# A change to a kernel

A Trainium2 kernel in raw Bass. Each change is traced through the code before it is run; then its result is given, and at the end why.

## The inputs

The reference program's inputs, by name, type and shape:

~~~text
L0_attn_x: float32 [8, 256, 128]
L0_attn_Wq: float32 [8, 128, 128]
L0_attn_bq: float32 [8, 128]
L0_attn_Wk: float32 [8, 128, 128]
L0_attn_bk: float32 [8, 128]
L0_attn_Wv: float32 [8, 128, 128]
L0_attn_bv: float32 [8, 128]
L0_attn_Wo: float32 [8, 128, 128]
L0_attn_bo: float32 [8, 128]
L0_attn_ln1_s: float32 [8, 128]
L0_attn_ln1_b: float32 [8, 128]
L0_attn_Wf1: float32 [8, 128, 512]
L0_attn_bf1: float32 [8, 512]
L0_attn_Wf2: float32 [8, 512, 128]
L0_attn_bf2: float32 [8, 128]
L0_attn_ln2_s: float32 [8, 128]
L0_attn_ln2_b: float32 [8, 128]
L0_ffn_router_w: float32 [128, 8]
L0_ffn_gate_w: float32 [8, 128, 128]
L0_ffn_up_w: float32 [8, 128, 128]
L0_ffn_down_w: float32 [8, 128, 128]
L0_ffn_shared_gate_w: float32 [128, 256]
L0_ffn_shared_up_w: float32 [128, 256]
L0_ffn_shared_down_w: float32 [256, 128]
L0_c: float32 [8, 128]
L0_wmod: float32 [128, 768]
~~~

## The kernel

This version passes the check below. Parts that the changes do not touch are left out, as marked.

~~~python
import math
from contextlib import ExitStack
import concourse.bass as bass
from concourse import mybir
ALU = mybir.AluOpType
ACT = mybir.ActivationFunctionType
F32 = mybir.dt.float32
BF16 = mybir.dt.bfloat16
AX_X = mybir.AxisListType.X
P = 128
NB, L, D = 8, 256, 128
LAYERS, F = 8, 512
E = 8
G = 512
CH = NB * L // G
HB = G // L
# ... lines 17 to 23 stand in the diff
                w_router, w_unit, ident_in, select_in, lower_in, out):
    with ExitStack() as ctx:
        def sb(name, shape, dt=F32):
            return ctx.enter_context(nc.sbuf_tensor(name, shape, dt))
        def sem(name):
            return ctx.enter_context(nc.semaphore(name))
        ident = sb("ident", [P, P])
        wqkv = sb("wqkv", [P, 3 * P])
        wo = sb("wo", [P, P])
        wf1 = sb("wf1", [P, F])
# ... lines 34 to 38 left out
        vbf2 = sb("vbf2", [P, 1])
        vln2 = sb("vln2", [P, 2])
        x0 = sb("x0", [P, CH, T, D])
        xs = [sb(f"xs{c}", [P, G]) for c in range(CH)]
        x2 = [sb(f"x2_{c}", [P, G]) for c in range(CH)]
        vt = [sb(f"vt{c}", [P, G]) for c in range(CH)]
        ek, eq = sb("ek", [P, G]), sb("eq", [P, G])
        mk, mq = sb("mk", [P, G]), sb("mq", [P, G])
        kk, qq, kv_full = sb("kk", [P, G]), sb("qq", [P, G]), sb("kv_full", [P, G])
        lden, dd = sb("lden", [P, G]), sb("dd", [P, G])
        rk_elu, rq_elu, kpos = sb("elu_k_fm", [P, G]), sb("elu_q_fm", [P, G]), sb("kpos", [P, HB])
        ksum, kvsum, rk = sb("ksum", [P, HB]), sb("kvsum", [P, HB]), sb("rk", [P, HB])
        ck, nck = sb("ck", [P, HB]), sb("nck", [P, HB])
# ... lines 52 to 62 stand in the diff
        wmod = sb("wmod", [P, 6 * D])
        mod = sb("mod", [P, 6, NB])
        m1 = sb("m1", [P, 2, NB])
        gt = sb("gt", [P, 2, NB])
        gsg, gab = sb("gsg", [P, 2, NB]), sb("gab", [P, 2, NB])
        wr = sb("wr", [P, E])
        wu = sb("wu", [P, U, 3, P])
        sel32, sel = sb("sel32", [3 * E, E * P]), sb("sel", [3 * E, E * P], BF16)
        lower = sb("lower", [P, E * E])
        zf = sb("zf", [P, G])
        hf = [sb(f"hf{c}", [P, G]) for c in range(CH)]
        mx, lg, ex = sb("mx", [P, T]), sb("lg", [P, T, E]), sb("ex", [P, T, E])
        sm, rsm = sb("sm", [P, T]), sb("rsm", [P, T])
        cmp_gt, cmp_eq = sb("cmp_gt", [P, T, E * E]), sb("cmp_eq", [P, T, E * E])
        cmp_lo, cmp_all = sb("cmp_lo", [P, T, E * E]), sb("cmp_all", [P, T, E * E])
        rank, comb, comb2 = sb("rank", [P, T, E]), sb("comb", [P, T, E]), sb("comb2", [P, T, E])
        res1, res2 = sb("res1", [P, T, E]), sb("res2", [P, T, E])
        cs = sb("cs", [P, T, 3, E], BF16)
        identb = sb("identb", [P, P], BF16)
        cst = [sb(f"cst{c}", [3 * E, G], BF16) for c in range(CH)]
        sg = [sb(f"sg{i}", [P, G]) for i in range(2)]
        su = [sb(f"su{i}", [P, G]) for i in range(2)]
        sc = [sb(f"sc{i}", [P, G]) for i in range(2)]
        yf = sb("yf", [P, G])
        ot = [sb(f"ot{i}", [P, T, D]) for i in range(2)]
# ... lines 88 to 93 stand in the diff
        consts_set = sem("consts_set")
        silu_c, mod_mm, mod_copied, mod_done = sem("silu_c"), sem("mod_mm"), sem("mod_copied"), sem("mod_done")
        ga_parts = sem("ga_parts")
        k_mm, q_mm, v_mm = sem("k_mm"), sem("q_mm"), sem("v_mm")
        ek_ready, eq_ready = sem("ek_ready"), sem("eq_ready")
        elu_k, elu_q, kpos_ready = sem("elu_k"), sem("elu_q"), sem("kpos_ready")
        mk_ready, k_ready, mq_ready, q_ready = sem("mk_ready"), sem("k_ready"), sem("mq_ready"), sem("q_ready")
        rk_ready, kv_ready, ck_ready, nck_ready = sem("rk_ready"), sem("kv_ready"), sem("ck_ready"), sem("nck_ready")
        lden_ready, dd_ready, v_ready = sem("lden_ready"), sem("dd_ready"), sem("v_ready")
        wo_mm, g1_ready, y1_ready = sem("wo_mm"), sem("g1_ready"), sem("y1_ready")
        ff1_mm, h_ready, ff2_mm, g2_ready, y2_ready = (sem("ff1_mm"), sem("h_ready"), sem("ff2_mm"),
                                                       sem("g2_ready"), sem("y2_ready"))
        x2_ready, x_ready = sem("x2_ready"), sem("x_ready")
        to_tm = {k: sem(f"to_tm{k}") for k in "BDF"}
        bn_done = {k: sem(f"bn_done{k}") for k in "IBDF"}
        agg_done = {k: sem(f"agg_done{k}") for k in "IBDF"}
        var_ready = {k: sem(f"var_ready{k}") for k in "IBDF"}
        rstd_ready = {k: sem(f"rstd_ready{k}") for k in "IBDF"}
# ... lines 112 to 119 stand in the diff
        sg_ready, su_ready, sc_ready = sem("sg_ready"), sem("su_ready"), sem("sc_ready")
# ... lines 121 to 126 stand in the diff
            return not isinstance(n, int) or 0 <= n < NI
        def wait(eng, s, value):
# ... lines 129 to 135 stand in the diff
            with eng.Fori(0, LAYERS - 1) as i:
# ... lines 137 to 144 stand in the diff
            sp.dma_start(ident[:], ident_in).then_inc(ld["const"], 16)
            for c in range(CH):
                sp.dma_start(x0[:, c, :, :].rearrange("p (h j) d -> p h j d", h=HB), x_rows[:, c]).then_inc(ld["x0"][c], 16)
            sp.dma_start(ct[:], c_t).then_inc(ld["mod"], 16)
            sp.dma_start(wmod[:], w_mod).then_inc(ld["mod"], 16)
            def layer_loads(l, first):
                if not first:
                    sp.wait_ge(v_mm, CH * l)
                sp.dma_start(wqkv[:], w_qkv[l]).then_inc(ld["wqkv"], 16)
# ... lines 154 to 194 left out
        MOE_LOADS = 16 * (3 + U)
        @block.tensor
        def _(pe):
            def transposes(out_bank, src, done):
                for j in range(T):
                    t = src[:, j, :] if len(src.shape) == 3 else src[:, j * P:(j + 1) * P]
                    mm = nc.tensor.transpose(out_bank[:, j * P:(j + 1) * P], t, ident[:])
                mm.then_inc(done, 1)
            pe.wait_ge(ld["const"], 16)
            pe.wait_ge(ld["mod"], 32)
            pe.wait_ge(silu_c, 1)
            for m in range(6):
                mm = nc.tensor.matmul(ps_y[:, m * NB:(m + 1) * NB], wmod[:, m * D:(m + 1) * D], sct[:],
                                      start=True, stop=True)
            mm.then_inc(mod_mm, 1)
# ... lines 210 to 216 stand in the diff
                    if c == 0:
                        pe.wait_ge(ld["wqkv"], 4 * a + 16)
                    if has(a - 3):
                        pe.wait_ge(h_ready, 4 * (a - 3) + 4)
                    elif has(a - 1):
                        pe.wait_ge(elu_k, a)
                    nc.tensor.matmul(ps_k[:], wqkv[:, 0:P], xs[c][:], start=True, stop=True).then_inc(k_mm, 1)
                    if has(a - 1):
                        pe.wait_ge(elu_q, a)
# ... lines 226 to 251 left out
                def ff2(j):
# ... lines 253 to 255 left out
                    mm = nc.tensor.matmul(ps_f0[:], wf2[:, j, :], hid[:, j, :], start=(j == 0), stop=(j == FJ - 1))
# ... lines 257 to 262 left out
                if has(b):
                    pe.wait_ge(v_ready, b + 1)
                    if (c - 1) % CH == 0:
                        pe.wait_ge(ld["wo"], 4 * b + 16)
                    wait(pe, x2_ready, b)
                    if isinstance(b, int) and b == 0:
                        pe.wait_ge(x_ready, CH)
                    nc.tensor.matmul(ps_b[:], wo[:], vt[(c - 1) % CH][:], start=True, stop=True).then_inc(wo_mm, 1)
# ... lines 271 to 276 stand in the diff
                    pe.wait_ge(y1_ready, b + 1)
                    transposes(ps_b, y1, to_tm["B"])
                if has(d):
                    pe.wait_ge(normed["D"], d + 1)
                    transposes(ps_d, xh["D"], to_fm["D"])
                if has(f):
# ... lines 283 to 315 stand in the diff
                if u == 0 and c:
# ... lines 317 to 351 stand in the diff
            nc.scalar.activation(sct[:], ct[:], ACT.Silu).then_inc(silu_c, 1)
            act.wait_ge(mod_done, 1)
            for c in range(CH):
                act.wait_ge(to_fm["I"], c + 1)
                for h in range(HB):
                    b = c * HB + h
                    ev = nc.scalar.activation(half(xs[c], h), half([ps_f0, ps_f1, ps_b, ps_d][c], h), ACT.Identity,
# ... lines 359 to 365 stand in the diff
                    if (c - 3) % CH == 0:
                        act.wait_ge(ld["vbf2"], 4 * d + 16)
                    nc.scalar.activation(g2[:], ps_f0[:], ACT.Gelu_apprx_tanh, bias=vbf2[:, 0:1]).then_inc(g2_ready, 1)
                if has(a) or has(b):
                    nc.scalar.preload_act_table_set(LN_SET)
                if has(b):
                    act.wait_ge(q_ready, b + 1)
                    act.wait_ge(k_ready, b + 1)
                    for h in range(HB):
                        ln = nc.scalar.activation(half(lden, h), half(qq, h), ACT.Ln,
                                                  bias=c_eps[:, 0:1], scale=ksum[:, h:h + 1])
                    ln.then_inc(lden_ready, 1)
                    act.wait_ge(lden_ready, b + 1)
                    nc.scalar.activation(dd[:], lden[:], ACT.Exp, bias=c_lneps[:, 0:1], scale=-1.0).then_inc(dd_ready, 1)
                if has(a):
                    act.wait_ge(k_mm, a + 1)
                    if c == 0:
                        act.wait_ge(ld["va"], 4 * a + 16)
                    nc.scalar.activation(ek[:], ps_k[:], ACT.Exp, bias=va[:, 0:1]).then_inc(ek_ready, 1)
                    act.wait_ge(q_mm, a + 1)
                    nc.scalar.activation(eq[:], ps_q[:], ACT.Exp, bias=va[:, 1:2]).then_inc(eq_ready, 1)
                for j in range(FJ):
                    if has(f):
                        act.wait_ge(ff1_mm, 4 * f + j + 1)
                        if j == 0 and (c - 2) % CH == 0:
                            act.wait_ge(ld["vbf1"], 4 * f + 16)
                        nc.scalar.activation(hid[:, j, :], ps_ff[j][:], ACT.Gelu_apprx_tanh,
                                             bias=vbf1[:, j:j + 1]).then_inc(h_ready, 1)
                    if j == 0 and has(b):
                        act.wait_ge(wo_mm, b + 1)
# ... lines 396 to 401 stand in the diff
                            act.wait_ge(ld["vln2"], 4 * d + 16)
# ... lines 403 to 425 stand in the diff
            nc.gpsimd.memset(c_half[:], -0.5).then_inc(consts_set, 1)
            nc.gpsimd.memset(c_eps[:], EPS_Z).then_inc(consts_set, 1)
            nc.gpsimd.memset(c_lneps[:], math.log(EPS_Z)).then_inc(consts_set, 1)
# ... lines 429 to 435 stand in the diff
                a, b, d = s, s - 1, s - 3
                if has(d):
                    pool.wait_ge(g2_ready, d + 1)
                    nc.gpsimd.tensor_tensor(y2[:], g2[:], x2[(c - 3) % CH][:], ALU.add).then_inc(y2_ready, 1)
                    rstd("D", d)
                if has(b):
                    pool.wait_ge(g1_ready, b + 1)
                    nc.gpsimd.tensor_tensor(y1[:], g1[:], xs[(c - 1) % CH][:], ALU.add).then_inc(y1_ready, 1)
                if has(a):
                    pool.wait_ge(elu_q, a + 1)
                    nc.gpsimd.tensor_tensor(qq[:], rq_elu[:], ones[:], ALU.add).then_inc(q_ready, 1)
# ... lines 447 to 477 stand in the diff
                return ps[:].rearrange("p (t d) -> p t d", t=T)
            dve.wait_ge(mod_mm, 1)
            nc.vector.tensor_copy(mod[:].rearrange("p m b -> p (m b)"), ps_y[:, 0:6 * NB]).then_inc(mod_copied, 1)
            dve.wait_ge(mod_copied, 1)
            for i, (cc, gg) in enumerate(((1, 2), (4, 5))):
                nc.vector.tensor_scalar(m1[:, i, :], mod[:, cc, :], 1.0, None, ALU.add).then_inc(ga_parts, 1)
                nc.vector.tensor_scalar(gsg[:, i, :], mod[:, gg, :], 0.0, 2.0, ALU.is_ge, ALU.mult).then_inc(ga_parts, 1)
                nc.vector.scalar_tensor_tensor(out=gab[:, i, :], in0=mod[:, gg, :], scalar=-1.0, in1=mod[:, gg, :],
                                               op0=ALU.mult, op1=ALU.max).then_inc(ga_parts, 1)
# ... lines 487 to 489 left out
            nc.vector.scalar_tensor_tensor(out=gt[:], in0=gsg[:], scalar=-1.0, in1=gab[:],
                                           op0=ALU.add, op1=ALU.mult).then_inc(mod_done, 1)
            for c in range(CH):
                dve.wait_ge(ld["x0"][c], 16)
                stats("I", c, x0[:, c], EPS_MOD)
# ... lines 495 to 501 stand in the diff
                    if (c - 2) % CH == 0:
                        dve.wait_ge(ld["vln1"], 4 * f + 16)
                    nc.vector.tensor_scalar(x2[(c - 2) % CH][:], ps_b[:], vln1[:, 0:1], vln1[:, 1:2],
                                            ALU.mult, ALU.add).then_inc(x2_ready, 1)
# ... lines 506 to 511 stand in the diff
                    for h in range(HB):
                        vv = nc.vector.tensor_scalar(half(vt[(c - 1) % CH], h), half(dd, h), nck[:, h:h + 1],
                                                     ck[:, h:h + 1], ALU.mult, ALU.add)
                    vv.then_inc(v_ready, 1)
                if has(a):
                    if c == 0:
                        dve.wait_ge(ld["va"], 16 * l + 16)
                    dve.wait_ge(ek_ready, a + 1)
                    nc.vector.tensor_scalar(mk[:], ek[:], 1.0, -1.0, ALU.min, ALU.add).then_inc(mk_ready, 1)
# ... lines 521 to 524 left out
                    normalize("D", d, tiles(ps_d))
# ... lines 526 to 540 left out
                    stats("B", b, tiles(ps_b), EPS_LN)
                if has(a):
# ... lines 543 to 547 left out
                    kv.then_inc(kv_ready, 1)
                    dve.wait_ge(kpos_ready, a + 1)
                    nc.vector.reciprocal(rk[:], kpos[:]).then_inc(rk_ready, 1)
                if has(b):
                    normalize("B", b, tiles(ps_b))
                if has(a):
                    dve.wait_ge(kv_ready, a + 1)
                    dve.wait_ge(rk_ready, a + 1)
                    nc.vector.tensor_tensor(ck[:], kvsum[:], rk[:], ALU.mult).then_inc(ck_ready, 1)
# ... lines 557 to 640 stand in the diff
    from concourse.bass_utils import run_bass_kernel_spmd
    def w(name):
        return np.asarray(inputs[name])
    def stack(*names):
        return np.ascontiguousarray(np.stack([w(n) for n in names], axis=-1))
    select = np.zeros((3, E, E, P), np.float32)
# ... lines 647 to 658 stand in the diff
        "w_o": w("L0_attn_Wo"),
        "w_f1": w("L0_attn_Wf1"),
        "w_f2": w("L0_attn_Wf2").reshape(LAYERS, FJ, P, D).transpose(0, 2, 1, 3),
        "v_a": stack("L0_attn_bk", "L0_attn_bq", "L0_attn_bv"),
        "v_bo": stack("L0_attn_bo"),
        "v_ln1": stack("L0_attn_ln1_s", "L0_attn_ln1_b"),
        "v_bf1": w("L0_attn_bf1").reshape(LAYERS, FJ, P).transpose(0, 2, 1),
# ... lines 666 to 678 left out
    result = nc.dram_tensor("out_0", (NB * L, D), F32, kind="ExternalOutput").ap()
# ... lines 680 to 682 left out
~~~

## The check

Each version is built for the chip and then run in the instruction-level simulator with its race detector on. The run must end, and the outputs must be finite and agree with the reference within bounds. A version can fail by a data race, a semaphore race, a deadlock, NaN or inf, wrong values, a read of memory that it has not written, or a refusal by the build. The simulator fills memory that was never written with NaN and refuses most reads of bytes that still belong to an earlier tile.

## Change 1, to the kernel above

~~~diff
--- before.py
+++ after.py
@@ -17,7 +17,8 @@
 T = G // P
 FJ = F // P
 NI = LAYERS * CH
-U = E + 2
+SHARED = 2
+U = SHARED + E
 EPS_LN, EPS_Z, EPS_MOD = 1e-6, 1e-6, 1e-5
 LN_SET = "natural_log_exp_and_others"
 def adaln_block(nc, x, w_qkv, w_o, w_f1, w_f2, v_a, v_bo, v_ln1, v_bf1, v_bf2, v_ln2, c_t, w_mod,
@@ -52,11 +53,12 @@
         g1, y1, g2, y2 = sb("g1", [P, G]), sb("y1", [P, G]), sb("g2", [P, G]), sb("y2", [P, G])
         hid = sb("hid", [P, FJ, G])
         xh = {k: sb(f"xh{k}", [P, T, D]) for k in "IBDF"}
-        st = {k: sb(f"st{k}", [P, T, 6]) for k in "IBDF"}
-        dif, mn, sq, dif2, mean = ({k: sb(f"{name}{k}", [P, T]) for k in "IBDF"}
+        rows = ["I", "B", "D", "F0", "F1"]
+        st = {k: sb(f"st{k}", [P, T, 6]) for k in rows}
+        dif, mn, sq, dif2, mean = ({k: sb(f"{name}{k}", [P, T]) for k in rows}
                                    for name in ("dif", "mn", "sq", "dif2", "mean"))
-        ve = {k: sb(f"ve{k}", [P, T]) for k in "IBDF"}
-        rs = {k: sb(f"rs{k}", [P, T]) for k in "IBDF"}
+        ve = {k: sb(f"ve{k}", [P, T]) for k in rows}
+        rs = {k: sb(f"rs{k}", [P, T]) for k in rows}
         ones = sb("ones", [P, G])
         c_eps, c_lneps, c_half = sb("c_eps", [P, 1]), sb("c_lneps", [P, 1]), sb("c_half", [P, T])
         ct, sct = sb("ct", [P, NB]), sb("sct", [P, NB])
@@ -88,6 +90,7 @@
         bank = [ctx.enter_context(nc.psum_tensor(f"bank{i}", [P, G], F32)) for i in range(8)]
         ps_k, ps_q, ps_v, ps_f0, ps_f1, ps_b, ps_d, ps_y = bank
         ps_ff = [ps_f0, ps_f1, ps_y, ps_k]
+        gate_bank, up_bank = [ps_k, ps_f1], [ps_b, ps_f0]
         ld = {k: sem(f"ld_{k}") for k in ("const", "mod", "moe", "wqkv", "va", "wo", "vbo", "vln1",
                                           "wf1", "vbf1", "wf2", "vbf2", "vln2")}
         ld["x0"] = [sem(f"ld_x0_{c}") for c in range(CH)]
@@ -112,8 +115,7 @@
         normed = {k: sem(f"normed{k}") for k in "IBDF"}
         to_fm = {k: sem(f"to_fm{k}") for k in "IBDF"}
         zf_ready, x_new, hf_ready = sem("zf_ready"), sem("x_new"), sem("hf_ready")
-        moe_consts, score_mm, mx_ready, lg_ready, ex_ready = (sem("moe_consts"), sem("score_mm"), sem("mx_ready"),
-                                                              sem("lg_ready"), sem("ex_ready"))
+        moe_consts, score_mm, lg_ready, ex_ready = (sem("moe_consts"), sem("score_mm"),                                                               sem("lg_ready"), sem("ex_ready"))
         rt = sem("rt")
         cs_ready, cst_mm, cst_ready = sem("cs_ready"), sem("cst_mm"), sem("cst_ready")
         gate_mm, up_mm, bc_mm, down_mm = sem("gate_mm"), sem("up_mm"), sem("bc_mm"), sem("down_mm")
@@ -121,6 +123,8 @@
         yf_ready, out_tm, ot_ready, stored = sem("yf_ready"), sem("out_tm"), sem("ot_ready"), [sem(f"stored{i}") for i in range(2)]
         x_rows = x.rearrange("(c h p j) d -> p c h j d", c=CH, h=HB, p=P)
         out_rows = out.rearrange("(c h p j) d -> p c h j d", c=CH, h=HB, p=P)
+        def buf(k, n):
+            return f"F{n % 2}" if k == "F" else k
         def half(ap, h):
             return ap[:, h * L:(h + 1) * L]
         def has(n):
@@ -129,7 +133,7 @@
             if not isinstance(value, int) or value > 0:
                 eng.wait_ge(s, value)
         def routed(i):
-            return i // U * E + min(i % U, E)
+            return i // U * E + max(i % U - SHARED, 0)
         def slots(eng, one_slot):
             for s in range(CH - 1):
                 one_slot(s, s % CH, s // CH)
@@ -137,8 +141,7 @@
                 for j in range(CH):
                     s = CH - 1 + j
                     one_slot(i * CH + s, s % CH, i + s // CH)
-            for s in range(NI - 1, NI + CH - 1):
-                one_slot(s, s % CH, s // CH)
+            one_slot(NI - 1, CH - 1, LAYERS - 1)
         block = ctx.enter_context(nc.Block())
         @block.sync
         def _(sp):
@@ -210,7 +213,7 @@
             for c in range(CH):
                 pe.wait_ge(normed["I"], c + 1)
                 transposes([ps_f0, ps_f1, ps_b, ps_d][c], xh["I"], to_fm["I"])
-            def slot(s, c, l):
+            def slot(s, c, l, between=None):
                 a, b, f, d = s, s - 1, s - 2, s - 3
                 if has(a):
                     pe.wait_ge(x_ready, a + 1)
@@ -271,6 +274,8 @@
                 if has(f):
                     ff2(0)
                     ff1(3)
+                if between:
+                    between()
                 if has(f):
                     ff2(1)
                 if has(b):
@@ -283,33 +288,46 @@
                     ff2(2)
                     ff2(3)
             slots(pe, slot)
-            def prep(c):
+            last = NI - 1
+            def zf_to_tm(c):
                 pe.wait_ge(zf_ready, c + 1)
+                if c == 0:
+                    pe.wait_ge(elu_q, NI)
+                if c:
+                    pe.wait_ge(x_new, c)
+                if c >= 2:
+                    pe.wait_ge(lg_ready, c - 1)
+                transposes(ps_q, zf, to_tm["F"])
+            def norm_to_fm(c):
+                pe.wait_ge(normed["F"], c + 1)
+                pe.wait_ge(kv_ready, NI)
                 if c:
                     pe.wait_ge(hf_ready, c)
-                transposes(ps_b, zf, to_tm["F"])
-                pe.wait_ge(normed["F"], c + 1)
-                transposes(ps_b, xh["F"], to_fm["F"])
+                if c >= 2:
+                    pe.wait_ge(cst_ready, c - 1)
+                transposes(ps_v, xh["F"], to_fm["F"])
+            def scores(c):
                 pe.wait_ge(hf_ready, c + 1)
+                pe.wait_ge(x_new, min(c + 2, CH))
+                if c:
+                    pe.wait_ge(lg_ready, c)
+                for j in range(T):
+                    mm = nc.tensor.matmul(ps_q[:, j * E:(j + 1) * E], hf[c][:, j * P:(j + 1) * P], wr[:],
+                                          start=True, stop=True)
+                mm.then_inc(score_mm, 1)
+            def weights_to_fm(c):
+                pe.wait_ge(cs_ready, c + 1)
+                pe.wait_ge(hf_ready, min(c + 2, CH))
                 if c:
                     pe.wait_ge(cst_ready, c)
-                for j in range(T):
-                    mm = nc.tensor.matmul(ps_d[:, j * E:(j + 1) * E], hf[c][:, j * P:(j + 1) * P], wr[:],
-                                          start=True, stop=True)
-                mm.then_inc(score_mm, 1)
-                pe.wait_ge(cs_ready, c + 1)
-                psb = ps_d[:].bitcast(BF16)
+                psb = ps_v[:].bitcast(BF16)
                 for j in range(T):
                     mm = nc.tensor.transpose(psb[0:3 * E, j * P:(j + 1) * P],
                                              cs[:, j, :, :].rearrange("p a e -> p (a e)"), identb[:])
                 mm.then_inc(cst_mm, 1)
-            pe.wait_ge(ld["moe"], MOE_LOADS)
-            pe.wait_ge(moe_consts, 2)
-            for c in range(CH):
-                prep(c)
             def down(i):
                 c, u = divmod(i, U)
-                if u < E:
+                if u >= SHARED:
                     pe.wait_ge(sc_ready, routed(i) + 1)
                 else:
                     pe.wait_ge(su_ready, i + 1)
@@ -317,35 +335,77 @@
                     pe.wait_ge(yf_ready, HB * c)
                 mm = nc.tensor.matmul(ps_y[:], wu[:, u, 2, :], sc[i % 2][:], start=(u == 0), stop=(u == U - 1))
                 mm.then_inc(down_mm, 1)
-            def finish(c):
+            def result_to_tm(c):
                 pe.wait_ge(yf_ready, HB * (c + 1))
+                pe.wait_ge(lg_ready, CH)
                 if c:
                     pe.wait_ge(ot_ready, c)
-                transposes(ps_b, yf, out_tm)
-            gb = [ps_k, ps_q]
-            ub = [ps_v, ps_f0]
+                transposes(ps_q, yf, out_tm)
+            zf_to_tm(0)
+            slot(NI, 0, LAYERS)
+            zf_to_tm(1)
+            slot(NI + 1, 1, LAYERS, lambda: norm_to_fm(0))
+            pe.wait_ge(ld["moe"], MOE_LOADS)
+            scores(0)
+            pe.wait_ge(h_ready, FJ * NI)
+            pe.wait_ge(x2_ready, NI)
             for i in range(CH * U):
                 c, u = divmod(i, U)
+                if i == 0:
+                    zf_to_tm(2)
+                if i == 1:
+                    pe.wait_ge(y2_ready, NI)
+                    pe.wait_ge(x_ready, last + CH)
+                    transposes(ps_d, y2, to_tm["D"])
+                    norm_to_fm(1)
+                if i == 2:
+                    pe.wait_ge(moe_consts, 2)
+                    weights_to_fm(0)
+                if i == 3:
+                    scores(1)
+                if i == 4:
+                    norm_to_fm(2)
+                if i == 6:
+                    zf_to_tm(3)
+                if i == 7:
+                    weights_to_fm(1)
+                if i == 8:
+                    scores(2)
+                if i == 9:
+                    norm_to_fm(3)
+                if i == 10:
+                    scores(3)
+                if i == 12:
+                    weights_to_fm(2)
+                if i == 15:
+                    weights_to_fm(3)
                 if u == 0:
                     pe.wait_ge(hf_ready, c + 1)
+                if i == 1:
+                    pe.wait_ge(g2_ready, NI)
                 if i >= 2:
                     pe.wait_ge(sg_ready, i - 1)
-                nc.tensor.matmul(gb[i % 2][:], wu[:, u, 0, :], hf[c][:], start=True, stop=True).then_inc(gate_mm, 1)
+                nc.tensor.matmul(gate_bank[i % 2][:], wu[:, u, 0, :], hf[c][:], start=True, stop=True).then_inc(gate_mm, 1)
                 if i >= 2:
                     pe.wait_ge(su_ready, i - 1)
-                nc.tensor.matmul(ub[i % 2][:], wu[:, u, 1, :], hf[c][:], start=True, stop=True).then_inc(up_mm, 1)
-                if u < E:
-                    if u == 0:
-                        pe.wait_ge(cst_ready, c + 1)
-                    if i:
-                        pe.wait_ge(sc_ready, routed(i))
-                    nc.tensor.matmul(ps_f1[:], sel[:, u * P:(u + 1) * P], cst[c][:], start=True, stop=True).then_inc(bc_mm, 1)
+                nc.tensor.matmul(up_bank[i % 2][:], wu[:, u, 1, :], hf[c][:], start=True, stop=True).then_inc(up_mm, 1)
                 if i:
                     down(i - 1)
-                if u == 1 and c:
-                    finish(c - 1)
+                if i == 2:
+                    pe.wait_ge(normed["D"], NI)
+                    transposes(ps_d, xh["D"], to_fm["D"])
+                    pe.wait_ge(x_ready, NI + CH)
+                if u >= SHARED:
+                    if u == SHARED:
+                        pe.wait_ge(cst_ready, c + 1)
+                    if routed(i):
+                        pe.wait_ge(sc_ready, routed(i))
+                    e = u - SHARED
+                    nc.tensor.matmul(ps_d[:], sel[:, e * P:(e + 1) * P], cst[c][:], start=True, stop=True).then_inc(bc_mm, 1)
+                if u == 3 and c:
+                    result_to_tm(c - 1)
             down(CH * U - 1)
-            finish(CH - 1)
+            result_to_tm(CH - 1)
         @block.scalar
         def _(act):
             act.wait_ge(ld["mod"], 32)
@@ -359,7 +419,7 @@
                                               bias=mod[:, 0, b:b + 1], scale=m1[:, 0, b:b + 1])
                 ev.then_inc(x_ready, 1)
             act.wait_ge(consts_set, 4)
-            def slot(s, c, l):
+            def slot(s, c, l, between=None):
                 a, b, f, d = s, s - 1, s - 2, s - 3
                 if has(d):
                     act.wait_ge(ff2_mm, d + 1)
@@ -396,6 +456,8 @@
                         if (c - 1) % CH == 0:
                             act.wait_ge(ld["vbo"], 4 * b + 16)
                         nc.scalar.activation(g1[:], ps_b[:], ACT.Gelu_apprx_tanh, bias=vbo[:, 0:1]).then_inc(g1_ready, 1)
+                    if j == 1 and between:
+                        between()
                     if j == 3 and has(d):
                         act.wait_ge(to_fm["D"], d + 1)
                         if (c - 3) % CH == 0:
@@ -403,23 +465,50 @@
                         nc.scalar.activation(xs[(c - 3) % CH][:], ps_d[:], ACT.Identity,
                                              bias=vln2[:, 1:2], scale=vln2[:, 0:1]).then_inc(x_ready, 1)
             slots(act, slot)
-            for c in range(CH):
+            def second_norm(c):
                 act.wait_ge(to_fm["F"], c + 1)
                 for h in range(HB):
                     b = c * HB + h
-                    ev = nc.scalar.activation(half(hf[c], h), half(ps_b, h), ACT.Identity,
+                    ev = nc.scalar.activation(half(hf[c], h), half(ps_v, h), ACT.Identity,
                                               bias=mod[:, 3, b:b + 1], scale=m1[:, 1, b:b + 1])
                 ev.then_inc(hf_ready, 1)
+            def exponentials(c):
                 act.wait_ge(lg_ready, c + 1)
                 nc.scalar.activation(ex[:], lg[:], ACT.Exp).then_inc(ex_ready, 1)
+            def weights(c):
                 act.wait_ge(cst_mm, c + 1)
-                nc.scalar.activation(cst[c][:], ps_d[:].bitcast(BF16)[0:3 * E, 0:G], ACT.Copy).then_inc(cst_ready, 1)
-            gb = [ps_k, ps_q]
+                nc.scalar.activation(cst[c][:], ps_v[:].bitcast(BF16)[0:3 * E, 0:G], ACT.Copy).then_inc(cst_ready, 1)
+            slot(NI, 0, LAYERS)
+            slot(NI + 1, 1, LAYERS, lambda: second_norm(0))
+            act.wait_ge(ff2_mm, NI)
+            nc.scalar.activation(g2[:], ps_f0[:], ACT.Gelu_apprx_tanh, bias=vbf2[:, 0:1]).then_inc(g2_ready, 1)
+            exponentials(0)
             for i in range(CH * U):
+                if i == 1:
+                    second_norm(1)
+                if i == 2:
+                    weights(0)
+                if i == 3:
+                    act.wait_ge(to_fm["D"], NI)
+                    nc.scalar.activation(xs[CH - 1][:], ps_d[:], ACT.Identity,
+                                         bias=vln2[:, 1:2], scale=vln2[:, 0:1]).then_inc(x_ready, 1)
+                if i == 4:
+                    exponentials(1)
+                    second_norm(2)
+                if i == 7:
+                    weights(1)
+                if i == 9:
+                    exponentials(2)
+                    second_norm(3)
+                if i == 12:
+                    exponentials(3)
+                    weights(2)
+                if i == 15:
+                    weights(3)
                 act.wait_ge(gate_mm, i + 1)
                 if i >= 2:
                     act.wait_ge(su_ready, i - 1)
-                nc.scalar.activation(sg[i % 2][:], gb[i % 2][:], ACT.Silu).then_inc(sg_ready, 1)
+                nc.scalar.activation(sg[i % 2][:], gate_bank[i % 2][:], ACT.Silu).then_inc(sg_ready, 1)
         @block.gpsimd
         def _(pool):
             nc.gpsimd.memset(ones[:], 1.0).then_inc(consts_set, 1)
@@ -429,7 +518,7 @@
             pool.wait_ge(consts_set, 4)
             def rstd(k, n):
                 pool.wait_ge(var_ready[k], n + 1)
-                nc.gpsimd.tensor_tensor(rs[k][:], ve[k][:], c_half[:], ALU.pow).then_inc(rstd_ready[k], 1)
+                nc.gpsimd.tensor_tensor(rs[buf(k, n)][:], ve[buf(k, n)][:], c_half[:], ALU.pow).then_inc(rstd_ready[k], 1)
             for c in range(CH):
                 rstd("I", c)
             def slot(s, c, l):
@@ -447,31 +536,38 @@
                 if has(b):
                     rstd("B", b)
             slots(pool, slot)
-            for c in range(CH):
-                rstd("F", c)
+            slot(NI, 0, LAYERS)
+            rstd("F", 0)
+            slot(NI + 1, 1, LAYERS)
+            rstd("F", 1)
+            slot(NI + 2, 2, LAYERS)
+            rstd("F", 2)
+            rstd("F", 3)
         @block.vector
         def _(dve):
             def stats(k, n, src, eps):
+                q = buf(k, n)
                 for j in range(T):
-                    bn = nc.vector.bn_stats(st[k][:, j, :], src[:, j, :])
+                    bn = nc.vector.bn_stats(st[q][:, j, :], src[:, j, :])
                 bn.then_inc(bn_done[k], 1)
                 dve.wait_ge(bn_done[k], n + 1)
-                s_even, s_odd = st[k][:, :, 1:3], st[k][:, :, 4:6]
-                nc.vector.tensor_tensor(dif[k][:], s_even[:, :, 0], s_odd[:, :, 0], ALU.subtract)
-                nc.vector.tensor_tensor(mn[k][:], s_even[:, :, 0], s_odd[:, :, 0], ALU.add)
-                nc.vector.scalar_tensor_tensor(out=sq[k][:], in0=s_even[:, :, 1], scalar=D * eps, in1=s_odd[:, :, 1],
+                s_even, s_odd = st[q][:, :, 1:3], st[q][:, :, 4:6]
+                nc.vector.tensor_tensor(dif[q][:], s_even[:, :, 0], s_odd[:, :, 0], ALU.subtract)
+                nc.vector.tensor_tensor(mn[q][:], s_even[:, :, 0], s_odd[:, :, 0], ALU.add)
+                nc.vector.scalar_tensor_tensor(out=sq[q][:], in0=s_even[:, :, 1], scalar=D * eps, in1=s_odd[:, :, 1],
                                                op0=ALU.add, op1=ALU.add).then_inc(agg_done[k], 1)
                 dve.wait_ge(agg_done[k], 2 * n + 1)
-                nc.vector.scalar_tensor_tensor(out=dif2[k][:], in0=dif[k][:], scalar=0.25, in1=dif[k][:],
+                nc.vector.scalar_tensor_tensor(out=dif2[q][:], in0=dif[q][:], scalar=0.25, in1=dif[q][:],
                                                op0=ALU.mult, op1=ALU.mult)
-                nc.vector.tensor_scalar(mean[k][:], mn[k][:], 0.5, None, ALU.mult).then_inc(agg_done[k], 1)
+                nc.vector.tensor_scalar(mean[q][:], mn[q][:], 0.5, None, ALU.mult).then_inc(agg_done[k], 1)
                 dve.wait_ge(agg_done[k], 2 * n + 2)
-                nc.vector.scalar_tensor_tensor(out=ve[k][:], in0=sq[k][:], scalar=1.0 / D, in1=dif2[k][:],
+                nc.vector.scalar_tensor_tensor(out=ve[q][:], in0=sq[q][:], scalar=1.0 / D, in1=dif2[q][:],
                                                op0=ALU.mult, op1=ALU.add).then_inc(var_ready[k], 1)
             def normalize(k, n, src):
+                q = buf(k, n)
                 dve.wait_ge(rstd_ready[k], n + 1)
                 for j in range(T):
-                    ap = nc.vector.tensor_scalar(xh[k][:, j, :], src[:, j, :], mean[k][:, j:j + 1], rs[k][:, j:j + 1],
+                    ap = nc.vector.tensor_scalar(xh[k][:, j, :], src[:, j, :], mean[q][:, j:j + 1], rs[q][:, j:j + 1],
                                                  ALU.subtract, ALU.mult)
                 ap.then_inc(normed[k], 1)
             def tiles(ps):
@@ -495,7 +591,7 @@
                 if c:
                     dve.wait_ge(to_fm["I"], c)
                 normalize("I", c, x0[:, c])
-            def slot(s, c, l):
+            def slot(s, c, l, between=None):
                 a, b, f, d = s, s - 1, s - 2, s - 3
                 if has(f):
                     dve.wait_ge(to_fm["B"], f + 1)
@@ -506,6 +602,8 @@
                 if has(d):
                     dve.wait_ge(to_tm["D"], d + 1)
                     stats("D", d, tiles(ps_d), EPS_LN)
+                if between:
+                    between()
                 if has(b):
                     dve.wait_ge(nck_ready, b + 1)
                     dve.wait_ge(dd_ready, b + 1)
@@ -557,84 +655,135 @@
                     dve.wait_ge(ck_ready, a + 1)
                     nc.vector.tensor_scalar(nck[:], ck[:], -1.0, None, ALU.mult).then_inc(nck_ready, 1)
             slots(dve, slot)
+            STEPS = 12
             def step(n, op):
                 op.then_inc(rt, 1)
                 dve.wait_ge(rt, n)
-            dve.wait_ge(ld["moe"], MOE_LOADS)
-            nc.vector.tensor_copy(sel[:], sel32[:]).then_inc(moe_consts, 1)
-            nc.vector.tensor_copy(identb[:], ident[:]).then_inc(moe_consts, 1)
-            STEPS = 13
-            for c in range(CH):
+            def scaled(c):
                 dve.wait_ge(x_ready, NI + c + 1)
                 for h in range(HB):
                     b = c * HB + h
                     z = nc.vector.tensor_scalar(half(zf, h), half(xs[c], h), gt[:, 0, b:b + 1], None, ALU.mult)
                 z.then_inc(zf_ready, 1)
+            def residual(c):
                 dve.wait_ge(to_tm["F"], c + 1)
-                nc.vector.tensor_tensor(x0[:, c], tiles(ps_b), x0[:, c], ALU.add).then_inc(x_new, 1)
+                nc.vector.tensor_tensor(x0[:, c], tiles(ps_q), x0[:, c], ALU.add).then_inc(x_new, 1)
                 dve.wait_ge(x_new, c + 1)
                 stats("F", c, x0[:, c], EPS_MOD)
+            def second_norm(c):
+                if c:
+                    dve.wait_ge(to_fm["F"], c)
                 normalize("F", c, x0[:, c])
+            own = lg[:].unsqueeze(3).to_broadcast([P, T, E, E])
+            other = lg[:].unsqueeze(2).to_broadcast([P, T, E, E])
+            low = lower[:].rearrange("p (a b) -> p a b", a=E).unsqueeze(1).to_broadcast([P, T, E, E])
+            def v4(t):
+                return t[:].rearrange("p t (a b) -> p t a b", a=E)
+            def route_scores(c):
+                n = STEPS * c
                 dve.wait_ge(score_mm, c + 1)
-                n = STEPS * c
-                sc3 = ps_d[:, 0:T * E].rearrange("p (t e) -> p t e", t=T)
-                nc.vector.tensor_reduce(mx[:], sc3, AX_X, ALU.max).then_inc(mx_ready, 1)
-                dve.wait_ge(mx_ready, c + 1)
-                nc.vector.tensor_tensor(lg[:], sc3, mx[:].unsqueeze(2).to_broadcast([P, T, E]),
+                score = ps_q[:, 0:T * E].rearrange("p (t e) -> p t e", t=T)
+                step(n + 1, nc.vector.tensor_reduce(mx[:], score, AX_X, ALU.max))
+                nc.vector.tensor_tensor(lg[:], score, mx[:].unsqueeze(2).to_broadcast([P, T, E]),
                                         ALU.subtract).then_inc(lg_ready, 1)
                 dve.wait_ge(lg_ready, c + 1)
-                own = lg[:].unsqueeze(3).to_broadcast([P, T, E, E])
-                other = lg[:].unsqueeze(2).to_broadcast([P, T, E, E])
-                low = lower[:].rearrange("p (a b) -> p a b", a=E).unsqueeze(1).to_broadcast([P, T, E, E])
-                def v4(t):
-                    return t[:].rearrange("p t (a b) -> p t a b", a=E)
-                step(n + 1, nc.vector.tensor_tensor(v4(cmp_gt), other, own, ALU.is_gt))
+                nc.vector.tensor_tensor(v4(cmp_gt), other, own, ALU.is_gt)
                 step(n + 2, nc.vector.tensor_tensor(v4(cmp_eq), other, own, ALU.is_equal))
+            def route_ranks(c):
+                n = STEPS * c
                 step(n + 3, nc.vector.tensor_tensor(v4(cmp_lo), v4(cmp_eq), low, ALU.mult))
                 step(n + 4, nc.vector.tensor_tensor(cmp_all[:], cmp_gt[:], cmp_lo[:], ALU.add))
                 step(n + 5, nc.vector.tensor_reduce(rank[:], v4(cmp_all), AX_X, ALU.add))
                 dve.wait_ge(ex_ready, c + 1)
                 step(n + 6, nc.vector.tensor_reduce(sm[:], ex[:], AX_X, ALU.add))
-                step(n + 7, nc.vector.reciprocal(rsm[:], sm[:]))
-                step(n + 8, nc.vector.scalar_tensor_tensor(out=comb[:], in0=rank[:], scalar=1.5, in1=ex[:],
+                nc.vector.reciprocal(rsm[:], sm[:])
+                step(n + 7, nc.vector.scalar_tensor_tensor(out=comb[:], in0=rank[:], scalar=1.5, in1=ex[:],
                                                            op0=ALU.is_lt, op1=ALU.mult))
-                step(n + 9, nc.vector.tensor_tensor(comb2[:], comb[:], rsm[:].unsqueeze(2).to_broadcast([P, T, E]),
+            def route_weights(c):
+                n = STEPS * c
+                step(n + 8, nc.vector.tensor_tensor(comb2[:], comb[:], rsm[:].unsqueeze(2).to_broadcast([P, T, E]),
                                                     ALU.mult))
                 if c:
                     dve.wait_ge(cst_mm, c)
-                step(n + 10, nc.vector.tensor_copy(cs[:, :, 0, :], comb2[:]))
-                step(n + 11, nc.vector.tensor_tensor(res1[:], comb2[:], cs[:, :, 0, :], ALU.subtract))
-                step(n + 12, nc.vector.tensor_copy(cs[:, :, 1, :], res1[:]))
-                step(n + 13, nc.vector.tensor_tensor(res2[:], res1[:], cs[:, :, 1, :], ALU.subtract))
+                step(n + 9, nc.vector.tensor_copy(cs[:, :, 0, :], comb2[:]))
+                step(n + 10, nc.vector.tensor_tensor(res1[:], comb2[:], cs[:, :, 0, :], ALU.subtract))
+                step(n + 11, nc.vector.tensor_copy(cs[:, :, 1, :], res1[:]))
+                step(n + 12, nc.vector.tensor_tensor(res2[:], res1[:], cs[:, :, 1, :], ALU.subtract))
                 nc.vector.tensor_copy(cs[:, :, 2, :], res2[:]).then_inc(cs_ready, 1)
-            def finish(c):
+            def result(c):
                 dve.wait_ge(out_tm, c + 1)
                 if c >= 2:
                     dve.wait_ge(stored[c % 2], 16 * (c // 2))
-                nc.vector.tensor_tensor(ot[c % 2][:], tiles(ps_b), x0[:, c], ALU.add).then_inc(ot_ready, 1)
-            ub = [ps_v, ps_f0]
+                nc.vector.tensor_tensor(ot[c % 2][:], tiles(ps_q), x0[:, c], ALU.add).then_inc(ot_ready, 1)
+            scaled(0)
+            slot(NI, 0, LAYERS)
+            residual(0)
+            scaled(1)
+            def between():
+                residual(1)
+                second_norm(0)
+            slot(NI + 1, 1, LAYERS, between)
+            dve.wait_ge(ld["moe"], MOE_LOADS)
+            nc.vector.tensor_copy(sel[:], sel32[:]).then_inc(moe_consts, 1)
+            nc.vector.tensor_copy(identb[:], ident[:]).then_inc(moe_consts, 1)
+            route_scores(0)
+            scaled(2)
+            second_norm(1)
+            route_ranks(0)
+            route_weights(0)
             for i in range(CH * U):
                 c, u = divmod(i, U)
+                if i == 0:
+                    residual(2)
+                if i == 1:
+                    dve.wait_ge(to_tm["D"], NI)
+                    stats("D", NI - 1, tiles(ps_d), EPS_LN)
+                if i == 2:
+                    normalize("D", NI - 1, tiles(ps_d))
+                    second_norm(2)
+                if i == 3:
+                    route_scores(1)
+                if i == 4:
+                    route_ranks(1)
+                    scaled(3)
+                if i == 5:
+                    route_weights(1)
+                if i == 6:
+                    residual(3)
+                if i == 7:
+                    second_norm(3)
+                if i == 8:
+                    route_scores(2)
+                if i == 9:
+                    route_ranks(2)
+                if i == 10:
+                    route_weights(2)
+                if i == 11:
+                    route_scores(3)
+                if i == 12:
+                    route_ranks(3)
+                if i == 13:
+                    route_weights(3)
                 dve.wait_ge(sg_ready, i + 1)
                 dve.wait_ge(up_mm, i + 1)
                 if i >= 2:
                     dve.wait_ge(down_mm, i - 1)
-                if u < E:
-                    nc.vector.tensor_tensor(su[i % 2][:], ub[i % 2][:], sg[i % 2][:], ALU.mult).then_inc(su_ready, 1)
+                if u >= SHARED:
+                    nc.vector.tensor_tensor(su[i % 2][:], up_bank[i % 2][:], sg[i % 2][:], ALU.mult).then_inc(su_ready, 1)
                     dve.wait_ge(su_ready, i + 1)
                     dve.wait_ge(bc_mm, routed(i) + 1)
-                    nc.vector.tensor_tensor(sc[i % 2][:], ps_f1[:], su[i % 2][:], ALU.mult).then_inc(sc_ready, 1)
+                    nc.vector.tensor_tensor(sc[i % 2][:], ps_d[:], su[i % 2][:], ALU.mult).then_inc(sc_ready, 1)
                 else:
-                    nc.vector.tensor_tensor(sc[i % 2][:], ub[i % 2][:], sg[i % 2][:], ALU.mult).then_inc(su_ready, 1)
-                if u == 2 and c:
-                    finish(c - 1)
+                    nc.vector.tensor_tensor(sc[i % 2][:], up_bank[i % 2][:], sg[i % 2][:], ALU.mult).then_inc(su_ready, 1)
+                if u == 4 and c:
+                    result(c - 1)
                 if u == U - 1:
                     dve.wait_ge(down_mm, i + 1)
                     for h in range(HB):
                         b = c * HB + h
                         nc.vector.tensor_scalar(half(yf, h), half(ps_y, h), gt[:, 1, b:b + 1], None,
                                                 ALU.mult).then_inc(yf_ready, 1)
-            finish(CH - 1)
+            result(CH - 1)
 def kernel(**inputs):
     import numpy as np
     import concourse.bacc as bacc
@@ -647,12 +796,12 @@
     for e in range(E):
         select[:, e, e, :] = 1.0
     lower = np.broadcast_to(np.tril(np.ones((E, E), np.float32), -1).reshape(1, E * E), (P, E * E))
-    sg = w("L0_ffn_shared_gate_w").reshape(D, 2, P).transpose(0, 1, 2)
+    sg = w("L0_ffn_shared_gate_w").reshape(D, 2, P)
     su = w("L0_ffn_shared_up_w").reshape(D, 2, P)
     sd = w("L0_ffn_shared_down_w").reshape(2, P, D).transpose(1, 0, 2)
-    gates = np.concatenate([w("L0_ffn_gate_w").transpose(1, 0, 2), sg], axis=1)
-    ups = np.concatenate([w("L0_ffn_up_w").transpose(1, 0, 2), su], axis=1)
-    downs = np.concatenate([w("L0_ffn_down_w").transpose(1, 0, 2), sd], axis=1)
+    gates = np.concatenate([sg, w("L0_ffn_gate_w").transpose(1, 0, 2)], axis=1)
+    ups = np.concatenate([su, w("L0_ffn_up_w").transpose(1, 0, 2)], axis=1)
+    downs = np.concatenate([sd, w("L0_ffn_down_w").transpose(1, 0, 2)], axis=1)
     arrays = {
         "x": w("L0_attn_x").reshape(NB * L, D),
         "w_qkv": np.concatenate([w("L0_attn_Wk"), w("L0_attn_Wq"), w("L0_attn_Wv")], axis=2),
~~~

### Trace

1. Hunks in order.
- `SHARED = 2`, and U stays 10.
- `rows` gives the statistics tiles `st, dif, mn, sq, dif2, mean, ve, rs` an F0 and an F1.
- `gate_bank` is [ps_k, ps_f1] and `up_bank` is [ps_b, ps_f0].
- `mx_ready` is dropped.
- `buf` and a new `routed` are defined; `slots` now ends at NI-1.
- PE: `between`, split prep helpers, a placement table by i, broadcasts in ps_d, results and scores in ps_q, norm and weights in ps_v.
- ACT, Pool and DVE: the same interleaving; STEPS is 12.
- Host: shared units come first in gates, ups and downs.

2. Do names and indices hold? NI=32, CH=4. `buf` maps F to F0/F1 and the others to themselves; semaphores and `xh` stay keyed by k. `routed`: i=2→0, 9→7, 10→8, 12→8, 39→31. `sel` uses e=u-2, and the host order matches. The new tiles add a few hundred bytes per partition. The names agree.

3. Are all four tail slots still done? Slots 32 and 33 are called explicitly. Slot 34 has only d=31. PE does y2→ps_d at i=1 and xh D→ps_d at i=2. ACT does g2 before its loop and xs[3] at i=3. DVE does stats D at i=1 and normalize at i=2. Pool calls `slot(NI + 2, 2, LAYERS)`. The vbf2 and vln2 loads of the last layer were waited for in slot 31, where (c-3)%4==0. Nothing of slot 34 is lost.

4. Does ps_q collide? zf_to_tm(0) waits `elu_q, NI`; the producer's line is left out, but ACT's eq read precedes it as the name's chain suggests. Then zf_to_tm(1) waits x_new 1. scores(0) waits x_new 2. zf_to_tm(2) waits lg_ready 1. scores(1) waits x_new 3. zf_to_tm(3) waits lg_ready 2. scores(2) waits x_new 4, scores(3) lg_ready 3, and result_to_tm(0) lg_ready 4; later results wait for ot_ready. Every overwrite follows the DVE read.

5. ps_v: norm(0) waits kv_ready 32. norm(1) waits hf_ready 1. weights(0) waits hf_ready 2. norm(2) waits cst_ready 1. weights(1) waits hf_ready 3. norm(3) waits cst_ready 2. weights(2) waits hf_ready 4. weights(3) waits cst_ready 3. The alternation of ACT reads and PE writes is fully covered.

6. ps_d: at i=1 the y2 transposes wait x_ready 35, so ACT's read for d=30 is over. At i=2 the wait is normed D 32, then `pe.wait_ge(x_ready, NI + CH)` = 36, then broadcast 0. Broadcast at i=3 waits sc_ready 1; at i=12 it waits sc_ready 8. That skip of the wait when routed is 0 is covered by x_ready 36.

7. Gate and up banks. ps_k, ps_f1 and ps_y were ff1 banks, released by h_ready 128. ps_b is released by x2_ready 32, whose read lies in slot 33. ps_f0 holds ff2 of f=31, released by g2_ready 32 at i=1, before up(1). In the loop gate(i) waits sg_ready i-1 and up(i) waits su_ready i-1, which are the reads of trip i-2. down(10) waits yf_ready 2 before restarting ps_y.

8. Does `between` in slot 33 deadlock? Before `between`, DVE waits to_tm D 31. On PE the printed code after `between` holds only ff2(1..3), to_tm B and to_fm D, so the D-to-tm transposes stand in the omitted lines earlier; they are not visible. DVE residual(1) needs to_tm F 2, issued by PE before slot 33. second_norm(0) needs rstd F 1, which Pool issues before its slot 33. PE norm_to_fm(0) then runs. ACT, at j==1, waits to_fm F 1 after hid 0 and 1; ff2(0) and ff1(3) already precede on PE. Pool's y2 for d=30 comes after rstd F 0, whose variance is from residual(0), before DVE's slot 33. No cycle appears.

9. zf_to_tm(0) sits before PE's slot 32. It needs zf_ready 1, from x_ready 33, d=28, done in ACT's slot 31. scaled(1) needs x_ready 34 from slot 32; scaled(2) needs 35 from slot 33; scaled(3) at DVE i=4 needs 36 from ACT i=3. Satisfiable.

10. Loop starts. Before it, DVE needs score_mm 1 (PE scores(0), hf_ready 1, x_new 2) and ex_ready 1 (ACT after g2). At i=0, residual(2) needs PE's zf_to_tm(2). At i=1, PE needs y2_ready 32: Pool reaches it after rstd F 1, fed by residual(1). down(0) waits su_ready 1, DVE i=0. At i=2, weights_to_fm(0) needs cs_ready 1 and hf_ready 2 (ACT i=1). down(1) needs su_ready 2. normed D 32 needs Pool's rstd D 31, after stats at DVE i=1. PE then waits x_ready 36. ACT reaches it at i=3 after sg(2), which needs cst_mm 1, gate_mm 3 and su_ready 1, all earlier. DVE i=2 holds at bc_mm 1, after normalize D. It moves on.

11. Middle trips. ACT i=4 needs lg_ready 2 (DVE 3) and to_fm F 3 (PE 4, normed F 3 from DVE 2). DVE 4 needs ex_ready 2. DVE 6 and PE 6 meet on zf 3. DVE 7 normalizes 3. PE 8 scores(2) feeds DVE 8. ACT 9 needs lg_ready 3 and to_fm F 4 from PE 9. DVE 9 ends with down_mm 10, which PE gives in i=10 after scores(3), whose hf_ready 4 comes from ACT 9. DVE 11 needs score_mm 4. ACT 12 needs lg_ready 4 and cst_mm 3 (PE 12, cs_ready 3 from DVE 10). PE 13 waits lg_ready 4 from DVE 11. PE 15 needs cs_ready 4 from DVE 13. Last trip i=39: down(39) waits sc_ready 32, then yf_ready 8 and the result.

12. Reuse of SBUF tiles. stats F 2 rewrites F0 after second_norm(0) in DVE's queue. Pool rewrites rs F0 only after var_ready F 3. stats F 3 at i=6 follows second_norm(1). xh F is guarded by `dve.wait_ge(to_fm["F"], c)`. zf: each scaled follows the preceding residual's to_tm wait. lg is rewritten at i=3 after ex_ready 1; ex is rewritten after lg_ready 2, which follows comb's read. cs waits cst_mm c. sc waits down_mm i-1, sg waits su_ready i-1. yf at i=19 follows the out_tm 1 wait at i=14.

13. DVE read-after-write without its own increment: cmp_gt, then cmp_eq carries step n+2. rsm, then comb carries step n+7, and comb2 comes after that wait. The Trainium skill's VectorE page warns that the drain does not make such a read safe; here a later in-order instruction's increment is waited for. Steps number 1 to 12 in each chunk, so rt ends at 48. mx is step n+1. VectorE gets one PSUM tensor in every new form, and GpSimd gets none, as the PSUM page requires.

14. Weighing: no fault on the printed lines. The riskiest new access is the first broadcast into ps_d at i=2, while ACT still owes its read for xs[3]; `pe.wait_ge(x_ready, NI + CH)` closes it. What remains is the omitted slot lines. The forecast is a pass.

Verdict before the run: it passes the check (chance of passing: 87 in 100).

### Result

The version passed the check.

## Why change 1 passed

A near version failed with a data race:

~~~text
RaceCondition: Single-core race (core 0)
WRITE(rsF) without proper synchronization with prior op READ(rsF) which is DVE instruction #1450, but this WRITE is only synchronized with DVE instructions through #1449.
Prior Instruction I-2369 : DVE TensorScalarPtr wait:S[rstd_readyF]>=1 out=[dt.float32@xhF_set:[[512, 128], [1, 128]]] in=[dt.float32@x0_set:[[2048, 128], [1, 128]], dt.float32@meanF_set:[[4, 128], [1, 1]], dt.float32@rsF_set:[[4, 128], [1, 1]]] op0=AluOpType.subtract reverse0=False op1=AluOpType.mult reverse1=False apply_transpose=False is_tensor_scalar_addr=False is_scalar_tensor_tensor=False is_tensor_tensor_scan=False negate_second_output=False 
[cut]
~~~

From that version to this one (the hunks that bear on the fault; one other is left out):

~~~diff
--- before.py
+++ after.py
@@ -54,9 +54,10 @@
         hid = sb("hid", [P, FJ, G])
         xh = {k: sb(f"xh{k}", [P, T, D]) for k in "IBDF"}
-        st = {k: sb(f"st{k}", [P, T, 6]) for k in "IBDF"}
-        dif, mn, sq, dif2, mean = ({k: sb(f"{name}{k}", [P, T]) for k in "IBDF"}
+        rows = ["I", "B", "D", "F0", "F1"]
+        st = {k: sb(f"st{k}", [P, T, 6]) for k in rows}
+        dif, mn, sq, dif2, mean = ({k: sb(f"{name}{k}", [P, T]) for k in rows}
                                    for name in ("dif", "mn", "sq", "dif2", "mean"))
-        ve = {k: sb(f"ve{k}", [P, T]) for k in "IBDF"}
-        rs = {k: sb(f"rs{k}", [P, T]) for k in "IBDF"}
+        ve = {k: sb(f"ve{k}", [P, T]) for k in rows}
+        rs = {k: sb(f"rs{k}", [P, T]) for k in rows}
         ones = sb("ones", [P, G])
         c_eps, c_lneps, c_half = sb("c_eps", [P, 1]), sb("c_lneps", [P, 1]), sb("c_half", [P, T])
@@ -124,4 +124,6 @@
         x_rows = x.rearrange("(c h p j) d -> p c h j d", c=CH, h=HB, p=P)
         out_rows = out.rearrange("(c h p j) d -> p c h j d", c=CH, h=HB, p=P)
+        def buf(k, n):
+            return f"F{n % 2}" if k == "F" else k
         def half(ap, h):
             return ap[:, h * L:(h + 1) * L]
@@ -517,5 +519,5 @@
             def rstd(k, n):
                 pool.wait_ge(var_ready[k], n + 1)
-                nc.gpsimd.tensor_tensor(rs[k][:], ve[k][:], c_half[:], ALU.pow).then_inc(rstd_ready[k], 1)
+                nc.gpsimd.tensor_tensor(rs[buf(k, n)][:], ve[buf(k, n)][:], c_half[:], ALU.pow).then_inc(rstd_ready[k], 1)
             for c in range(CH):
                 rstd("I", c)
@@ -545,24 +547,26 @@
         def _(dve):
             def stats(k, n, src, eps):
+                q = buf(k, n)
                 for j in range(T):
-                    bn = nc.vector.bn_stats(st[k][:, j, :], src[:, j, :])
+                    bn = nc.vector.bn_stats(st[q][:, j, :], src[:, j, :])
                 bn.then_inc(bn_done[k], 1)
                 dve.wait_ge(bn_done[k], n + 1)
-                s_even, s_odd = st[k][:, :, 1:3], st[k][:, :, 4:6]
-                nc.vector.tensor_tensor(dif[k][:], s_even[:, :, 0], s_odd[:, :, 0], ALU.subtract)
-                nc.vector.tensor_tensor(mn[k][:], s_even[:, :, 0], s_odd[:, :, 0], ALU.add)
-                nc.vector.scalar_tensor_tensor(out=sq[k][:], in0=s_even[:, :, 1], scalar=D * eps, in1=s_odd[:, :, 1],
+                s_even, s_odd = st[q][:, :, 1:3], st[q][:, :, 4:6]
+                nc.vector.tensor_tensor(dif[q][:], s_even[:, :, 0], s_odd[:, :, 0], ALU.subtract)
+                nc.vector.tensor_tensor(mn[q][:], s_even[:, :, 0], s_odd[:, :, 0], ALU.add)
+                nc.vector.scalar_tensor_tensor(out=sq[q][:], in0=s_even[:, :, 1], scalar=D * eps, in1=s_odd[:, :, 1],
                                                op0=ALU.add, op1=ALU.add).then_inc(agg_done[k], 1)
                 dve.wait_ge(agg_done[k], 2 * n + 1)
-                nc.vector.scalar_tensor_tensor(out=dif2[k][:], in0=dif[k][:], scalar=0.25, in1=dif[k][:],
+                nc.vector.scalar_tensor_tensor(out=dif2[q][:], in0=dif[q][:], scalar=0.25, in1=dif[q][:],
                                                op0=ALU.mult, op1=ALU.mult)
-                nc.vector.tensor_scalar(mean[k][:], mn[k][:], 0.5, None, ALU.mult).then_inc(agg_done[k], 1)
+                nc.vector.tensor_scalar(mean[q][:], mn[q][:], 0.5, None, ALU.mult).then_inc(agg_done[k], 1)
                 dve.wait_ge(agg_done[k], 2 * n + 2)
-                nc.vector.scalar_tensor_tensor(out=ve[k][:], in0=sq[k][:], scalar=1.0 / D, in1=dif2[k][:],
+                nc.vector.scalar_tensor_tensor(out=ve[q][:], in0=sq[q][:], scalar=1.0 / D, in1=dif2[q][:],
                                                op0=ALU.mult, op1=ALU.add).then_inc(var_ready[k], 1)
             def normalize(k, n, src):
+                q = buf(k, n)
                 dve.wait_ge(rstd_ready[k], n + 1)
                 for j in range(T):
-                    ap = nc.vector.tensor_scalar(xh[k][:, j, :], src[:, j, :], mean[k][:, j:j + 1], rs[k][:, j:j + 1],
+                    ap = nc.vector.tensor_scalar(xh[k][:, j, :], src[:, j, :], mean[q][:, j:j + 1], rs[q][:, j:j + 1],
                                                  ALU.subtract, ALU.mult)
                 ap.then_inc(normed[k], 1)
~~~

The riskiest order is in `between()`: `residual(1)` runs before `second_norm(0)`. So `stats("F", 1, ...)` and its `var_ready` increment come ahead of the normalize that still reads chunk 0's statistics. Pool's `rstd("F", 1)` waits only for `var_ready[k]` at 2, which says nothing about that later read.

In the near version both chunks used `rsF`. The message names a DVE read of `rsF` waiting on `rstd_readyF` at 1, which is `normalize("F", 0, ...)`, at #1450. The write is synchronized only through #1449, likely the `ve` instruction that raises `var_ready`; the writer is likely Pool's `rstd("F", 1)`. The code shows a second harm there: `meanF` would already hold chunk 1's mean, in DVE's own order. Its values were not run to a comparison.

`return f"F{n % 2}" if k == "F" else k` separates them. Chunk 1 uses F1 while chunk 0 is unread in F0. F0 is next written by `residual(2)` at i=0, after `second_norm(0)`, and Pool's write waits for `var_ready` at 3. F1 is next written by `residual(3)` at i=6, after `second_norm(1)`. The original kernel could share one F because its loop ran `normalize("F", c, x0[:, c])` before the next chunk's stats. The deciding rule, that a write must be ordered after the prior read, comes from the message; the distances come from the code.

On a chip. No chip run of this version is shown, and a pass in the simulator leaves that open.

The trace in hindsight. The forecast was right. Step 12 decided it: it places stats F 2 after `second_norm(0)`, Pool's rewrite of `rs` F0 after `var_ready` F 3, and stats F 3 at i=6 after `second_norm(1)`; all recount correctly. Step 14 ranked the `ps_d` broadcast as riskiest; the near run shows that the F statistics were at least as exposed, and the trace never says that one F set would break in `between()`. Step 4 guessed at the producer of `elu_q`, step 5 took `kv_ready` as the release of `ps_v`, and step 8 rested on the omitted D-to-tm transposes. The pass settles these doubts for the simulator only.

To carry over. When a change starts the next chunk's statistics before the previous chunk's normalize, check each tile that normalize reads for a second copy. Check too that the other engine's rewrite is ordered after the last read of that copy, as by a wait for an increment on that read or on a later compute instruction of its engine.
